# A change to a kernel

A Trainium2 kernel in raw Bass. Each change is traced through the code before it is run; then its result is given, and at the end why.

## The inputs

From the reference program:

~~~python
kernel_name = 'mk_adaln_d2_jaxref_r8_89d2e4'
~~~

The reference program's inputs, by name, type and shape:

~~~text
L0_attn_inputs: float32 [1, 2048, 128]
L0_attn_WQ: float32 [128, 128]
L0_attn_WK: float32 [128, 128]
L0_attn_WV: float32 [128, 128]
L0_ffn_Wr: float32 [128, 16]
L0_ffn_br: float32 [16]
L0_ffn_W1: float32 [16, 128, 512]
L0_ffn_b1: float32 [16, 512]
L0_ffn_W2: float32 [16, 512, 128]
L0_ffn_b2: float32 [16, 128]
L0_c: float32 [1, 128]
L0_wmod: float32 [128, 768]
L1_attn_W_qkvb: float32 [3088, 128]
L1_attn_W_o: float32 [128, 1024]
L1_attn_ln_g: float32 [128]
L1_attn_ln_b: float32 [128]
L1_ffn_gate_w: float32 [128, 16]
L1_ffn_gate_b: float32 [16]
L1_ffn_w1: float32 [16, 128, 176]
L1_ffn_b1: float32 [16, 176]
L1_ffn_w3: float32 [16, 128, 176]
L1_ffn_b3: float32 [16, 176]
L1_ffn_w2: float32 [16, 176, 128]
L1_ffn_b2: float32 [16, 128]
L1_ffn_sw1: float32 [128, 352]
L1_ffn_sb1: float32 [352]
L1_ffn_sw3: float32 [128, 352]
L1_ffn_sb3: float32 [352]
L1_ffn_sw2: float32 [352, 128]
L1_ffn_sb2: float32 [128]
L1_c: float32 [1, 128]
L1_wmod: float32 [128, 768]
~~~

## The kernel

This version passes the check below. Parts that the changes do not touch are left out, as marked.

~~~python
import functools
from contextlib import ExitStack
import concourse.bass as bass
from concourse import mybir
ALU = mybir.AluOpType
ACT = mybir.ActivationFunctionType
AX_X = mybir.AxisListType.X
F32 = mybir.dt.float32
BF16 = mybir.dt.bfloat16
I32 = mybir.dt.int32
U32 = mybir.dt.uint32
P = 128
# ... lines 13 to 17 left out
def settle(eng, passed):
    eng.sem_inc(passed, 1)
# ... lines 20 to 34 left out
def run_unrolled(n, ring, work, steps=None):
    deepest = max(lag for lag, _ in work)
    for s in range(n + deepest if steps is None else steps):
        for lag, stage in work:
            if 0 <= s - lag < n:
                stage(s - lag, (s - lag) % ring, (s - lag) // ring)
# ... lines 41 to 54 left out
def run_slots(eng, n, ring, work, look_up=None):
    deepest = max(lag for lag, _ in work)
    entries = [None] * n
# ... lines 58 to 66 left out
def build(nc, x, WQ, WK, WV, Wr0, br0, W1, b1, W2, b2, c01, wmod0, wmod1,
          WqkvbT, WoT, ln_g, ln_b, Wr1, br1, w1, b1e, w3, b3e, w2, b2e,
          sw1, sb1, sw3, sb3, sw2, sb2, out):
    T, D = x.shape
    NT = T // P
    E = Wr0.shape[1]
    H0 = W1.shape[2]
    C0 = H0 // P
    H1 = w1.shape[2]
    K1 = H1 // 2
    HS = sw1.shape[1]
    SC = [(a, min(P, HS - a)) for a in range(0, HS, P)]
    NH = 16
    DH = (WqkvbT.shape[1] - NH) // (3 * NH)
    HD = NH * DH
# ... lines 82 to 84 left out
    TOPK = 2
    NX = 16
# ... lines 87 to 95 left out
    with ExitStack() as ctx:
        def sb(name, shape, dt=F32):
            return ctx.enter_context(nc.sbuf_tensor(name, shape, dt))
        def sem(name):
            return ctx.enter_context(nc.semaphore(name))
# ... lines 101 to 103 left out
        big = sb("big", [P, 2 * E * H0])
# ... lines 105 to 107 left out
        o13, o2, ob = 0, 2 * E * H1, 2 * E * H1 + 2 * E * D
        w13s = big[:, o13:o13 + 2 * E * H1]
        w2s = big[0:K1, o2:o2 + 2 * E * D]
        bias_big = sb("bias_big", [P, 2 * E * H1])
# ... lines 112 to 117 left out
        Wo = late[:, 3 * HD + NH:4 * HD + NH].rearrange("p (c d) -> p c d", c=HD // P)
        lnB = late[:, 4 * HD + NH:4 * HD + NH + 2 * D].rearrange("p (k d) -> p k d", k=2)
# ... lines 120 to 123 left out
        sw2s = sb("sw2s", [P, len(SC), D])
        sb13 = sb("sb13", [P, 2, len(SC)])
        cT = sb("cT", [P, 2])
        ident = sb("ident", [P, P])
        band = sb("band", [P, WIN])
        before = sb("before", [P, P], BF16)
        ones = sb("ones", [P, P], BF16)
        zeros = sb("zeros", [P, RW])
        result_row = sb("result_row", [P, NT, TOPK], I32)
        expert_id = sb("expert_id", [P, E])
# ... lines 134 to 139 stand in the diff
        gB = sb("gB", [P, 2, 2, D])
        gates = sb("gates", [P, NT, TOPK])
        lnG = sb("lnG", [P, 2, D])
# ... lines 143 to 147 left out
        rows_all = sb("rows", [P, NR * TOPK * RW])
        rows = rows_all[:, :].rearrange("p (b k w) -> p b k w", b=NR, k=TOPK)
# ... lines 150 to 155 left out
        cumt = sb("cumt", [P, 3, E])
# ... lines 157 to 160 left out
        work = sb("work", [P, 7168])
# ... lines 162 to 174 left out
        free = ob + 12 * D
        ef = (work[:, 0:2 * HD], big[:, free:free + 2 * HD])
        rf = (work[:, 2 * HD:4 * HD], big[:, free + 2 * HD:free + 4 * HD])
        vc = work[:, 4 * HD:5 * HD]
        vT = work[:, 5 * HD:6 * HD]
        cent = sb("cent", [P, P])
# ... lines 181 to 187 stand in the diff
        yb = [work[:, 6784 + D * b:6784 + D * b + D] for b in range(2)]
        xgT = [work[:, 2080 + P * b:2080 + P * b + P] for b in range(2)]
        hb = [work[:, 2336 + H0 * b:2336 + H0 * (b + 1)] for b in range(2)]
        hbT = [work[:, 3360 + H0 * b:3360 + H0 * (b + 1)] for b in range(2)]
        act1 = [work[:, 4384 + 176 * b:4384 + 176 * b + H1] for b in range(2)]
        sh_at = ob + 12 * D
        sh_silu = [big[:, sh_at + 512 * c:sh_at + 512 * (c + 1)] for c in range(len(SC))]
        sh_gated = [[big[:, sh_at + 512 * c:sh_at + 512 * (c + 1)]
                     for c in range(len(SC) * (1 + d), len(SC) * (2 + d))] for d in range(2)]
        last_rows = SC[-1][1]
        s_consts = sem("constants_made")
        passed = sem("passed")
        ld_silu = sem("ld_silu")
        ld_c, ld_attn, ld_router = sem("ld_c"), sem("ld_attn"), sem("ld_router")
        ld_c1 = sem("ld_c1")
        ld_x = [sem(f"ld_x{g}") for g in range(NT // 4)]
        ld_w0, ld_w1, ld_l1 = sem("ld_experts0"), sem("ld_experts1"), sem("ld_layer1")
# ... lines 205 to 231 left out
        def ln_scale(dve, n, src, t, b):
            dve.wait_ge(n["rstd"], 2 * t + 2)
            dve.tensor_scalar(n["xn"][t % len(n["xn"])], src, n["mv"][:, b, 0:1], n["r"][:, b, 1:2],
                              ALU.subtract, ALU.mult).then_inc(n["normed"], 1)
# ... lines 236 to 257 left out
                "top": sb(n + "top", [P, kept, 2, 8]),
# ... lines 259 to 266 left out
                "at": sb(n + "at", [P, NT // 2, 4], I32),
# ... lines 268 to 288 left out
        def pe_transpose(pe, r, t, b):
            pe.wait_ge(r["ln"]["normed"], t + 1)
            after(pe, r["h"], t)
            pe.transpose(r["xT_ps"], r["ln"]["xn"][t % len(r["ln"]["xn"])], ident[:, :]).then_inc(r["xT"], 1)
# ... lines 293 to 304 left out
        def pick_parts(dve, r):
# ... lines 306 to 311 left out
            def largest(t, h, g, k):
# ... lines 313 to 315 left out
                for i in range(2):
                    dve.max(r["top"][:, c, i, :], r["lg"][:, c, i, :]).then_inc(r["picked"], 1)
            def indices(t, h, g, k):
                c = g if r["layer"] else h
                lg, top, dx = r["lg"][:, c, :, :], r["top"][:, c, :, :], r["dx"][:, (2 * E + 4) * h:(2 * E + 4) * (h + 1)]
                dve.wait_ge(r["picked"], k + 3)
                settle(dve, passed)
                for i in range(2):
                    dve.max_index(r["ti"][:, h, i, :], top[:, i, :], lg[:, i, :]).then_inc(r["picked"], 1)
# ... lines 325 to 327 left out
                dve.tensor_tensor(dx[:, 0:2 * E].rearrange("p (i e) -> p i e", i=2), lg,
                                  top[:, :, 0:1].to_broadcast([P, 2, E]), ALU.subtract).then_inc(r["picked"], 1)
                dve.tensor_tensor(dx[:, 2 * E:2 * E + 4].rearrange("p (i k) -> p i k", i=2), top[:, :, 0:2],
                                  top[:, :, 0:1].to_broadcast([P, 2, 2]), ALU.subtract).then_inc(r["picked"], 1)
# ... lines 332 to 337 left out
            def both(t, h, g, k):
                dve.wait_ge(r["picked"], k + PICK[r["layer"]] - 1)
                after(dve, r["rank"], g - 1)
                dve.tensor_tensor(r["pick"][:, h, :, :], r["hot"][:, h, :, 0, :], r["hot"][:, h, :, 1, :],
                                  ALU.add).then_inc(r["picked"], 1)
# ... lines 343 to 370 left out
        def place_parts(dve, r):
            def by_expert(t, h, g, k):
                dve.wait_ge(r["rank"], g + 1)
                dve.tensor_tensor(r["rk"][:, h, :, :], r["rank_ps"],
                                  region_at[:, :].unsqueeze(1).to_broadcast([P, 2, E]),
                                  ALU.add).then_inc(r["placed"], 1)
                dve.tensor_tensor(macc[:, r["layer"], :, :], macc[:, r["layer"], :, :], r["pick"][:, h, :, :],
                                  ALU.add).then_inc(r["placed"], 1)
            def chosen(t, h, g, k):
                dve.wait_ge(r["placed"], k + 1)
                dve.tensor_tensor(r["sel"][:, h, :, :, :], r["hot"][:, h, :, :, :],
                                  r["rk"][:, h, :, :].unsqueeze(2).to_broadcast([P, 2, 2, E]),
                                  ALU.mult).then_inc(r["placed"], 1)
# ... lines 384 to 387 left out
                dve.reduce_sum(r["se"][:, 0, 2 * h:2 * h + 2], r["ex"][:, c:c + 2 * E].rearrange("p (i e) -> p i e", i=2),
                               AX_X).then_inc(r["gated"], 1)
            def summed(t, h, g, k):
                dve.wait_ge(r["placed"], k + 3)
                dve.reduce_max(r["at"][:, g, :],
                               r["sel"][:, h, :, :, :].rearrange("p i k e -> p (i k) e"), AX_X).then_inc(r["placed"], 1)
# ... lines 394 to 397 left out
            def stored(t, h, g, k):
                dve.wait_ge(r["gated"], GATE * g + 2)
                c = (2 * E + 4) * h + 2 * E
                dve.tensor_tensor(rows0[:, t - 1:t + 1, :, D + 1],
                                  r["ex"][:, c:c + 4].rearrange("p (i k) -> p i k", i=2),
                                  r["se"][:, 1, 2 * h:2 * h + 2].unsqueeze(2).to_broadcast([P, 2, 2]),
                                  ALU.mult).then_inc(r["gated"], 1)
            return [of_group(part, RANK) for part in (by_expert, chosen, summed, stored)]
        def pool_double(pool, r, t, b):
# ... lines 407 to 410 left out
            pool.tensor_copy(rows[:, a, :, D:D + 1].rearrange("p k a -> p (k a)").bitcast(I32),
                             result_row[:, bass.ds(t, 1), :].rearrange("p a k -> p (a k)")).then_inc(r["doubled"], 1)
# ... lines 413 to 435 left out
        b_q, b_qT, b_s, b_sm = sem("b_q"), sem("b_qT"), sem("b_scores"), sem("b_masked")
        b_nm, b_p, b_pT, b_pTc = sem("b_negmax"), sem("b_exp"), sem("b_pT"), sem("b_pTc")
        b_o, b_inv, b_x = sem("b_out"), sem("b_inverse"), sem("b_x")
# ... lines 439 to 444 stand in the diff
        e_yb = sem("e_biased_result")
        e_xT, e_xTc, e_h, e_hb, e_hT, e_hTc, e_o, e_yo = (
            sem("e_xT"), sem("e_xTc"), sem("e_hidden"), sem("e_hb"), sem("e_hT"), sem("e_hTc"),
            sem("e_out"), sem("e_yo"))
        e_silu, e_act = sem("e_silu"), sem("e_act")
        d_x = sem("d_x")
        d_g = [sem(f"d_results{h}") for h in range(2)]
        d_xT, d_h, d_q, d_k, d_v, d_b = sem("d_xT"), sem("d_h"), sem("d_q"), sem("d_k"), sem("d_v"), sem("d_beta")
# ... lines 453 to 455 left out
        d_vT, d_vTc, d_o, d_y = sem("d_vT"), sem("d_vTc"), sem("d_out"), sem("d_y")
        f_one = sem("f_bias_rows")
        f_h, f_a, f_g, f_o, f_x = (sem("f_hidden"), sem("f_act"), sem("f_gated"), sem("f_out"),
# ... lines 459 to 475 stand in the diff
            return look_up
        def uses(b):
            return len(range(b, SLOTS, NX))
        def hidden_half(b, c):
            return bank[:, 1 + 2 * (2 * c // C0) + b % 2, (c % (C0 // 2)) * P:(c % (C0 // 2) + 1) * P]
        def landed(l, t):
            return 32 * (t // NX) if l == 0 else 32 * uses(t % NX) + 16 * (t // NX)
        def moved(l, t):
            return 16 * (l * uses(t % NX) + t // NX)
        def all_row(ap, n):
            return ap.rearrange("(a n) -> a n", a=1).to_broadcast([P, n])
        def xt(t):
            return xres[:, bass.ds(t * D, D)]
        block = ctx.enter_context(nc.Block())
        @block.sync
        def _(sp):
            sp.dma_start(cT[:, :], c01).then_inc(ld_silu, 16)
            for g in range(NT // 4):
                sp.dma_start(xres[:, 4 * g * D:4 * (g + 1) * D].rearrange("p (t d) -> p t d", d=D),
                             x[4 * g * P:4 * (g + 1) * P, :].rearrange("(t p) d -> p t d", p=P)).then_inc(ld_x[g], 16)
# ... lines 496 to 507 left out
            def load_layer1():
                sp.dma_start(Wqkvb[:, :], WqkvbT).then_inc(ld_l1, 16)
                sp.dma_start(Wo[:, :, :], WoT.rearrange("(c p) d -> p c d", p=P)).then_inc(ld_l1, 16)
                for k, w in enumerate((ln_g, ln_b)):
                    sp.dma_start(lnB[:, k, :], all_row(w, D)).then_inc(ld_l1, 16)
                for k, (w, b) in enumerate(((sw1, sb1), (sw3, sb3))):
                    sp.dma_start(sw13[:, k, :], w).then_inc(ld_l1, 16)
                    for c, (a, m) in enumerate(SC):
                        sp.dma_start(sb13[0:m, k, c:c + 1], b[a:a + m].rearrange("(p a) -> p a", a=1)).then_inc(ld_l1, 16)
                for c, (a, m) in enumerate(SC):
                    sp.dma_start(sw2s[0:m, c, :], sw2[a:a + m, :]).then_inc(ld_l1, 16)
                a, m = SC[-1]
                sp.dma_start(sw2s[m:m + 1, len(SC) - 1, :], sb2.rearrange("(a n) -> a n", a=1)).then_inc(ld_l1, 16)
            for l in range(2):
# ... lines 522 to 531 left out
                def load(t, b, q, row):
# ... lines 533 to 537 left out
                    sp.dma_start(xg[b], xs[l][bass.ds(row, P), :]).then_inc(e_x[b], 16)
                def load_expert(t):
# ... lines 540 to 542 left out
                    sp.dma_start(w1r[t % NW].rearrange("p (a h) -> p a h", a=1),
                                 W1[bass.ds(e, 1), :, :].rearrange("e d h -> d e h")).then_inc(e_x[t % NX], 16)
                place = table(mybir.EngineType.SP, tbl, 0, ROWS - P)
                if l == 0:
# ... lines 547 to 550 left out
                    for s in range(SLOTS + NW):
                        if s < SLOTS:
                            load(s, s % NX, s // NX, place(s, 1)[0])
                        if LEAD <= s < NW:
                            load_expert(s)
                        if s >= 2 * NW:
                            load_expert(s - NW)
                    load_layer1()
# ... lines 559 to 566 stand in the diff
                    bv = bias_big[:, 0:2 * E * H1].rearrange("p (e k h) -> p e k h", e=E, k=2)
                    for k, (w, bias) in enumerate(((w1, b1e), (w3, b3e))):
                        sp.dma_start(w13v[:, e, k, :], w[e, :, :].rearrange("e d h -> d e h")).then_inc(ld_w1, 16)
                        sp.dma_start(bv[:, e, k, :], bias[e, :].rearrange("(a e) h -> a e h", a=1)
                                     .to_broadcast([P, 1, H1])).then_inc(ld_w1, 16)
                    sp.dma_start(w2s.rearrange("p (e c d) -> p e c d", e=E, c=2)[:, e, :, :],
                                 w2[e, :, :].rearrange("e (c p) d -> p e c d", p=K1)).then_inc(ld_w1, 16)
                    sp.dma_start(b2B[:, :].rearrange("p (e d) -> p e d", e=E)[:, e, :],
                                 b2e[e, :].rearrange("(a e) d -> a e d", a=1).to_broadcast([P, 1, D])).then_inc(ld_w1, 16)
                def results(t, b, q):
                    if b % 2:
                        return
# ... lines 579 to 593 stand in the diff
                                     pair_rows(1, 2 * h)).then_inc(g_g[h], 16)
                    for h in range(NT // 2):
                        sp.wait_ge(g_x, 2 * h + 2)
                        sp.dma_start(out[2 * h * P:2 * (h + 1) * P, :].rearrange("(a p) d -> p a d", a=2),
# ... lines 598 to 603 stand in the diff
            pool.memset(eps[:, :], EPS)
            pool.memset(ones[:, :], 1.0)
            pool.memset(macc[:, :, :, :], 0.0)
            pool.memset(hT[:, 0:BAND], 0.0)
# ... lines 608 to 614 left out
            pool.iota(result_row[:, :, :], [[TOPK * P, NT], [1, TOPK]], base=0, channel_multiplier=TOPK)
            pool.memset(ident[:, :], 0.0)
            pool.memset(band[:, :], 1.0)
            pool.memset(before[:, :], 1.0)
# ... lines 619 to 624 stand in the diff
            pool.affine_select(out=ident[:, :], in_=ident[:, :], compare_op=ALU.not_equal, fill=1.0, base=0,
                               pattern=[[1, P]], channel_multiplier=-1)
            pool.affine_select(out=band[:, :], in_=band[:, :], compare_op=ALU.is_ge, fill=0.0, base=0,
                               pattern=[[1, WIN]], channel_multiplier=-1)
            pool.memset(zeros[:, D:D + 1].bitcast(I32), NOWHERE)
            pool.affine_select(out=before[:, :], in_=before[:, :], compare_op=ALU.is_ge, fill=0.0, base=-1,
                               pattern=[[1, P]], channel_multiplier=-1)
            pool.affine_select(out=upto[:, :], in_=upto[:, :], compare_op=ALU.is_ge, fill=0.0, base=0,
                               pattern=[[1, E]], channel_multiplier=-1).then_inc(s_consts, 1)
            pool.wait_ge(s_consts, 2)
            pool.affine_select(out=band[:, :], in_=band[:, :], compare_op=ALU.is_ge, fill=0.0, base=2 * BAND - 1,
                               pattern=[[-1, WIN]], channel_multiplier=1).then_inc(s_consts, 1)
# ... lines 637 to 666 left out
            def scatter_results(l):
                def stage(t, b, q, e):
                    pool.wait_ge(e_yo, l * SLOTS + t + 1)
                    pool.indirect_dma_start(ys[l], bass.IndirectOffsetOnAxis(xg[b][:, D:D + 1].bitcast(I32), 0),
                                            yo[b], None,
                                            bounds_check=TOPK * T - 1, oob_is_err=False).then_inc(e_y[b], 16)
                return stage
            run_slots(pool, SLOTS, NX, [(0, scatter_results(0))])
            def add_results(t, b, q):
# ... lines 676 to 682 stand in the diff
                pool.tensor_tensor(rf[b % 2][:, 0:HD], f[:, 0:HD], f[:, HD:2 * HD], ALU.mult).then_inc(d_qk, 1)
            def residual(t, b, q):
                pool.wait_ge(ln4["normed"], t + 1)
                pool.tensor_tensor(ya[b], ln4["xn"][b], lnG[:, 0, :], ALU.mult).then_inc(d_y, 1)
                pool.wait_ge(d_y, 3 * t + 1)
                pool.tensor_tensor(ya[b], ya[b], lnG[:, 1, :], ALU.add).then_inc(d_y, 1)
                pool.wait_ge(d_y, 3 * t + 2)
                pool.tensor_tensor(xt(t), xt(t), ya[b], ALU.add).then_inc(d_y, 1)
# ... lines 691 to 708 left out
        def _(act):
            act.dma_start(wmod[:, 0, :], wmod0).then_inc(ld_c, 16)
            act.preload_act_table_set("natural_log_exp_and_others")
            for k, w in ((1, WK), (2, WV)):
                act.dma_start(Wa[:, k, :], w).then_inc(ld_attn, 16)
            act.wait_ge(ld_silu, 16)
            act.activation(sc[:, 0, :], cT[:, :], ACT.Exp, scale=-1.0).then_inc(s_silu_act, 1)
            act.dma_start(wmod[:, 1, :], wmod1).then_inc(ld_c1, 16)
            act.dma_start(Wa[:, 0, :], WQ).then_inc(ld_attn, 16)
# ... lines 718 to 773 left out
            def relu(t, b, q, e):
                act.wait_ge(e_h, t + 1)
                after(act, e_o, t - 1)
                for c in range(C0 // 2):
                    last = act.activation(hbT[b % 2][:, c * P:(c + 1) * P], hidden_half(b, c), ACT.Relu,
                                          bias=b1c[:, bass.ds(e * C0 + c, 1)])
                last.then_inc(e_hTc, 1)
            zero_rows(act, mybir.EngineType.Activation, 0, E // 2, E // 2)
            act.wait_ge(s_mod_ready, 5)
            run_slots(act, SLOTS, NX, [(0, tokens(0, router0["ss"])), (0, None), (1, relu)],
                      table(mybir.EngineType.Activation, tbl, P, E - 1))
            def hidden1(t, b, q):
                act.wait_ge(d_xT, t + 1)
                after(act, d_o, t - 3)
                act.activation(h3T[b], turned1, ACT.Identity,
                               bias=mcol[:, 1, 0:1], scale=mcol[:, 1, 1:2]).then_inc(d_h, 1)
            def negatives(k, ready, bk):
                def stage(t, b, q):
                    act.wait_ge(ready, t + 1)
                    after(act, d_sum, DS * (t - 2) + 6)
                    act.activation(rf[b % 2][:, k * HD:(k + 1) * HD], bank[:, bk:bk + 2, :].rearrange("p a n -> p (a n)"),
# ... lines 795 to 836 left out
            def shared_silu(t):
                for c, (a, m) in enumerate(SC):
# ... lines 839 to 841 left out
                    else:
                        act.wait_ge(f_h, 2 * (len(SC) * t + c) + 1)
                        act.wait_ge(f_g, len(SC) * t + c + 1)
                        act.activation(sh_silu[c][0:m, :], bank[0:m, 2 * c, :], ACT.Silu,
                                       bias=sb13[0:m, 0, c:c + 1]).then_inc(f_a, 1)
            def ones_row(d):
                act.copy(sh_gated[d][-1][last_rows:last_rows + 1, :].rearrange("p (a n) -> p a n", n=P),
                         ones[last_rows:last_rows + 1, :].unsqueeze(1).to_broadcast([1, 512 // P, P])).then_inc(f_one, 1)
# ... lines 850 to 871 left out
            def silu(t, b, q, e):
                act.wait_ge(e_hb, SLOTS + t + 1)
                after(act, e_hT, t - 1)
                act.activation(act1[b % 2], hb[b % 2][:, 0:H1], ACT.Silu).then_inc(e_silu, 1)
# ... lines 876 to 884 left out
        def _(dve):
            steps = [0]
            def link(ins):
                steps[0] += 1
                ins.then_inc(s_silu, 1)
                dve.wait_ge(s_silu, steps[0])
# ... lines 891 to 894 left out
            dve.tensor_copy(siluB[:, :, :], sc[:, 3, :].unsqueeze(2).to_broadcast([P, 2, P])).then_inc(s_mod_used, 1)
            def stats(g):
                dve.wait_ge(ld_x[g], 16)
                settle(dve, passed)
                for t in range(4 * g, 4 * g + 4):
                    dve.bn_stats(stats1[:, t, :], xt(t)).then_inc(a_st, 1)
# ... lines 901 to 905 left out
            def columns(l):
                cols = bank[:, (7, 2)[l], 4 * l:4 * l + 4].rearrange("p (k i) -> p k i", k=2)
                mcols = mcol[:, l, :].rearrange("p (k i) -> p k i", k=2)
                dve.tensor_scalar(mcols[:, :, 0], cols[:, :, 0], 1.0, None, ALU.mult).then_inc(s_mod_ready, 1)
                dve.tensor_scalar(mcols[:, :, 1], cols[:, :, 1], 1.0, None, ALU.add).then_inc(s_mod_ready, 1)
# ... lines 911 to 924 left out
            def last_values():
                dve.wait_ge(a_vp, NT // 4 + 1)
                dve.tensor_tensor(V[0:2 * BAND, NT, 0:D], bank[0:2 * BAND, 2, 0:D],
                                  gB[0:2 * BAND, 0, 0, :], ALU.mult).then_inc(a_v, 1)
            def scaled(g):
                dve.wait_ge(a_rstd, 2 * g + 2)
                after(dve, a_xT, g - 1)
                for t in range(4 * g, 4 * g + 4):
                    dve.tensor_scalar(xn1[:, t % 8, :], xt(t), mv1[:, t, 0:1], r1[:, 1, t:t + 1],
                                      ALU.subtract, ALU.mult).then_inc(a_n, 1)
# ... lines 935 to 950 left out
            def block_sums(g):
                n = 8 + (g == NT // 4 - 1)
                dve.wait_ge(a_h, g + 1)
                dve.reduce_sum(hblk[:, 8 * g:8 * g + n],
                               hT[:, 512 * g:512 * g + 2 * BAND * n].rearrange("p (j n) -> p j n", n=2 * BAND),
                               AX_X).then_inc(a_hs, 1)
            for g in range(NT // 4):
                block_sums(g)
            def window_sums():
                dve.wait_ge(a_hs, NT // 4)
                dve.reduce_sum(htot[:, :], hblk[:, :], AX_X).then_inc(a_hs, 1)
                even = hblk[:, 0:2 * NT].rearrange("p (t k) -> p t k", k=2)
                dve.tensor_tensor(hwin[:, 0, :], even[:, :, 0], even[:, :, 1], ALU.add).then_inc(a_hs, 1)
                dve.wait_ge(a_hs, NT // 4 + 2)
                dve.scalar_tensor_tensor(hwin[:, 1, :], hwin[:, 0, :], htot[:, :],
                                         hblk[:, 1:2 * NT + 1].rearrange("p (t k) -> p t k", k=2)[:, :, 1],
                                         ALU.subtract, ALU.add).then_inc(a_hs, 1)
            dve.wait_ge(s_consts, 3)
            def outside_rows(g):
# ... lines 970 to 974 left out
                dve.scalar_tensor_tensor(ends_of[half][2 * BAND:2 * BAND + 1, 4 * (g % 2):4 * (g % 2) + 4, 0:D],
                                         bank[2 * BAND:2 * BAND + 1, (6, 7, 2, 2)[g], :].rearrange("p (i n) -> p i n", i=4),
                                         -1.0, gB[2 * BAND:2 * BAND + 1, 0, 0, :].unsqueeze(1).to_broadcast([1, 4, D]),
                                         ALU.mult, ALU.mult).then_inc(a_wr, 1)
# ... lines 979 to 994 left out
            def masked(t, b, q):
# ... lines 996 to 998 left out
                dve.tensor_tensor_reduce(sm[:, b % 2, 0:WIN], bank[:, 1, 0:WIN], band[:, :],
                                         float(D) ** -0.5, 0.0, ALU.mult, ALU.max, st6[:, 0, b:b + 1]).then_inc(b_sm, 1)
            def negated(t, b, q):
                dve.wait_ge(b_sm, t + 1)
                dve.tensor_scalar(st6[:, 2, b:b + 1], st6[:, 0, b:b + 1], -1.0, None, ALU.mult).then_inc(b_nm, 1)
# ... lines 1004 to 1006 left out
            def add_attended(t, b, q):
                dve.wait_ge(b_inv, t + 1)
                dve.scalar_tensor_tensor(xt(t), bank[:, 4, 0:D], st6[:, 1, b:b + 1], xt(t),
                                         ALU.mult, ALU.add).then_inc(b_x, 1)
# ... lines 1011 to 1015 left out
            def norm2(t, b, q):
                dve.wait_ge(ln2["rstd"], 2 * t + 2)
                dve.tensor_scalar(rows0[:, t, :, 0:D], xt(t).unsqueeze(1).to_broadcast([P, TOPK, D]),
                                  ln2["mv"][:, b, 0:1], ln2["r"][:, b, 1:2],
                                  ALU.subtract, ALU.mult).then_inc(ln2["normed"], 1)
            picks, places = pick_parts(dve, router0), place_parts(dve, router0)
# ... lines 1022 to 1036 left out
            def places_of_slots(l):
                step = functools.partial(table_step, l)
                dve.wait_ge(t_cum, l + 1)
                step(4, dve.tensor_copy(cumt[:, 0, :], cumulated))
                step(5, dve.tensor_scalar(cumt[:, 1, :], cumt[:, 0, :], slot_id[:, :], None, ALU.is_le))
                step(6, dve.tensor_tensor(cumt[:, 2, :], cumt[:, 0, :], cumt[:, 1, :], ALU.mult))
                step(7, dve.reduce_sum(sl[:, 0:1], cumt[:, 1, :], AX_X))
                step(8, dve.reduce_max(sl[:, 1:2], cumt[:, 2, :], AX_X))
                step(9, dve.tensor_scalar(sl[:, 2:3], sl[:, 1:2], slot_id[:, :], -float(P), ALU.subtract, ALU.mult))
                step(10, dve.scalar_tensor_tensor(slot_vals[:, 0:1], sl[:, 0:1], float(REGION), sl[:, 2:3],
                                                  ALU.mult, ALU.add))
                step(11, dve.tensor_scalar(slot_vals[:, 1:2], sl[:, 0:1], float(E - 1), None, ALU.min))
            def slots_as_row(l):
# ... lines 1050 to 1058 stand in the diff
                for c in range(C0 // 2, C0):
                    last = dve.tensor_scalar(hbT[b % 2][:, c * P:(c + 1) * P], hidden_half(b, c),
                                             b1c[:, bass.ds(e * C0 + c, 1)], 0.0, ALU.add, ALU.max)
                last.then_inc(e_hb, 1)
            def biased(t, b, q, e):
                dve.wait_ge(e_h, SLOTS + t + 1)
                after(dve, e_act, t - 1)
                dve.tensor_tensor(hb[b % 2][:, 0:2 * H1], bank[:, 1 + b % 2, 0:2 * H1],
                                  bias_big[:, bass.ds(e * 2 * H1, 2 * H1)], ALU.add).then_inc(e_hb, 1)
            def result(t, b, q, e):
                dve.wait_ge(e_o, t + 1)
                after(dve, e_yo, t - 1)
                dve.tensor_tensor(yb[b % 2], bank[:, 5 + b % 2, 0:D], b2B[:, bass.ds(e * D, D)],
                                  ALU.add).then_inc(e_yb, 1)
            def gated_result(t, b, q, e):
                dve.wait_ge(e_yb, t + 1)
                after(dve, e_y[b], moved(0, t))
                dve.scalar_tensor_tensor(yo[b], yb[b % 2], xg[b][:, D + 1:D + 2], gB[:, 0, 1, :],
                                         ALU.mult, ALU.mult).then_inc(e_yo, 1)
            dve.wait_ge(s_mod, 4)
            dve.tensor_copy(b1c[:, :], bank[:, 3, 0:E * C0]).then_inc(s_mod_ready, 1)
            dve.wait_ge(ld_w0, 32 + 16 * E)
# ... lines 1081 to 1096 stand in the diff
            def feature(k):
                def stage(t, b, q):
                    dve.wait_ge(d_e, 4 * t + 2 * k + 2)
                    dve.scalar_tensor_tensor(ef[b % 2][:, k * HD:(k + 1) * HD],
                                             bank[:, 2 * k:2 * k + 2, :].rearrange("p a n -> p (a n)"), 0.0,
                                             ef[b % 2][:, k * HD:(k + 1) * HD], ALU.max, ALU.add).then_inc(d_f, 1)
                return stage
            def feature_sums(t, b, q):
                dve.wait_ge(d_f, 2 * t + 2)
                dve.reduce_sum(qk_sums[:, :, :], ef[b % 2].rearrange("p (k h d) -> p k h d", k=2, h=NH), AX_X).then_inc(d_sum, 1)
            def sums_product(t, b, q):
                dve.wait_ge(d_sum, DS * t + 1)
                dve.tensor_tensor(sums[:, 1, :], qk_sums[:, 0, :], qk_sums[:, 1, :], ALU.mult).then_inc(d_sum, 1)
# ... lines 1110 to 1117 left out
            def sigmoid(t, b, q):
                dve.wait_ge(d_sum, DS * t + 4)
                dve.tensor_tensor(sums[:, 4, :], sums[:, 3, :], eb[:, b % 2, 2, :], ALU.mult).then_inc(d_sum, 1)
            def qk_reduced(t, b, q):
                dve.wait_ge(d_qk, t + 1)
                dve.reduce_sum(sums[:, 0, :], rf[b % 2][:, 0:HD].rearrange("p (h d) -> p h d", h=NH), AX_X).then_inc(d_sum, 1)
            def coefficient(t, b, q):
                dve.wait_ge(d_sum, DS * t + 6)
                dve.scalar_tensor_tensor(sums[:, 5, :], sums[:, 0, :], float(DH) ** -0.5, sums[:, 4, :],
                                         ALU.mult, ALU.mult).then_inc(d_sum, 1)
            def weighted(t, b, q):
# ... lines 1129 to 1132 left out
                for k in range(2):
                    n = NH // 2
                    dve.tensor_tensor(vc[:, k * 512:(k + 1) * 512].rearrange("p (h d) -> p h d", h=n),
                                      bank[:, 4 + k, :].rearrange("p (h d) -> p h d", h=n),
                                      sums[:, 5, k * n:(k + 1) * n].unsqueeze(2).to_broadcast([P, n, DH]),
                                      ALU.mult).then_inc(d_sum, 1)
# ... lines 1139 to 1146 left out
            def scale3(t, b, q):
                after(dve, d_xT, t - 1)
                ln_scale(dve, ln3, xt(t), t, b)
            def moments5(t, b, q):
                ln_moments(dve, ln5, t, b)
            picks, places = pick_parts(dve, router1), place_parts(dve, router1)
            run_unrolled(NT, 4, [
                (3, sigmoid_inverse), (3, sigmoid), (3, qk_reduced), (5, moments5), (3, coefficient), (1, scale3),
# ... lines 1155 to 1161 stand in the diff
                dve.tensor_scalar(sh_gated[0][c][0:m, :], bank[0:m, 2 * c + 1, :], sb13[0:m, 1, c:c + 1], None,
                                  ALU.add).then_inc(f_g, 1)
            def shared_gate(t, c):
                m = SC[c][1]
                dve.wait_ge(f_a, len(SC) * (t + 1) + c + 1)
                if t == 0:
                    dve.wait_ge(f_g, c + 1)
                    dve.tensor_tensor(sh_gated[0][c][0:m, :], sh_gated[0][c][0:m, :], sh_silu[c][0:m, :],
                                      ALU.mult).then_inc(f_g, 1)
                else:
                    after(dve, f_o, t - 1)
                    dve.wait_ge(f_h, 2 * (len(SC) * t + c) + 2)
                    dve.scalar_tensor_tensor(sh_gated[t % 2][c][0:m, :], bank[0:m, 2 * c + 1, :], sb13[0:m, 1, c:c + 1],
                                             sh_silu[c][0:m, :], ALU.add, ALU.mult).then_inc(f_g, 1)
            def shared_add(t):
                dve.wait_ge(f_o, t + 1)
                xi = xres[:, t * 512:(t + 1) * 512]
                dve.tensor_tensor(xi, xi, bank[:, 6, :], ALU.add).then_inc(f_x, 1)
# ... lines 1180 to 1211 left out
            for c in range(len(SC)):
                shared_gate(1, c)
            tiles_of_experts(1)
            shared_add(0)
            places_of_slots(1)
# ... lines 1217 to 1222 stand in the diff
            shared_add(2)
            gate_differences()
            shared_add(3)
            dve.wait_ge(ld_w1, 96 * E)
            def result1(t, b, q, e):
                dve.wait_ge(e_o, SLOTS + t + 1)
                after(dve, e_yo, SLOTS + t - 1)
                dve.tensor_tensor(yb[b % 2], bank[:, 5 + b % 2, 0:D], b2B[:, bass.ds(e * D, D)],
                                  ALU.add).then_inc(e_yb, 1)
            def scaled_result1(t, b, q, e):
                dve.wait_ge(e_yb, SLOTS + t + 1)
                after(dve, e_y[b], moved(1, t))
                dve.tensor_tensor(yo[b], yb[b % 2], gB[:, 1, 1, :], ALU.mult).then_inc(e_yo, 1)
            def gated(t, b, q, e):
                dve.wait_ge(e_silu, t + 1)
                dve.tensor_tensor(act1[b % 2], act1[b % 2], hb[b % 2][:, H1:2 * H1], ALU.mult).then_inc(e_act, 1)
# ... lines 1239 to 1242 left out
            dve.reduce_sum(router1["se"][:, 0, :], ex1, AX_X).then_inc(router1["gated"], 1)
# ... lines 1244 to 1246 left out
            dve.tensor_tensor(gates[:, :, :], top_ex, router1["se"][:, 1, :].unsqueeze(2).to_broadcast([P, NT, TOPK]),
                              ALU.mult).then_inc(router1["gated"], 1)
            dve.wait_ge(router1["gated"], 5)
            def add_result(t, k):
                y = y_all[:, (2 * t + k) * D:(2 * t + k + 1) * D]
# ... lines 1252 to 1258 stand in the diff
                    dve.wait_ge(g_first, t + 1)
                    add_result(t, 1)
        @block.tensor
        def _(pe):
            pe.wait_ge(s_mod_used, 1)
            pe.wait_ge(ld_c, 16)
# ... lines 1265 to 1296 left out
            pe.wait_ge(ld_attn, 48)
# ... lines 1298 to 1305 left out
            def beside(s):
# ... lines 1307 to 1341 left out
                elif s == 12:
                    pe.wait_ge(a_wr, 6)
                    pe.wait_ge(ld_c1, 16)
# ... lines 1345 to 1582 left out
def kernel(**inputs):
# ... lines 1584 to 1587 left out
    T, D = a["L0_attn_inputs"].shape[1:]
    NH, DH = 16, 64
# ... lines 1590 to 1615 left out
~~~

## The check

Each version is built for the chip and then run in the instruction-level simulator with its race detector on. The run must end, and the outputs must be finite and agree with the reference within bounds. A version can fail by a data race, a semaphore race, a deadlock, NaN or inf, wrong values, a read of memory that it has not written, or a refusal by the build. The simulator fills memory that was never written with NaN and refuses most reads of bytes that still belong to an earlier tile. The race detector takes semaphore waits and drains, with what follows from them, as order. Queue order serves between TensorE's matmuls and transposes, except in the row-tile case below; on another engine it does not order a compute instruction's write after an earlier compute instruction's read, whatever the distance. It also counts as data races, when nothing orders them, two engines on one PSUM bank and 32-partition quadrant, reads included; two matmuls from different row tiles of one tiling mode into one bank and quadrant; and two Pool instructions in which different Q7 cores both read or both write the same 16 partitions, the cores being counted from each operand's start partition. A wait on an engine's compute instruction covers its earlier compute instructions. Most reads of SBUF or PSUM bytes last written under another tensor's name are refused, padding included.

## Change 1, to the kernel above

~~~diff
--- before.py
+++ after.py
@@ -134,6 +134,9 @@
         region_at = sb("region_at", [P, E])
         upto = sb("upto", [E, E])
         slot_id = sb("slot_id", [P, 1])
+        round_up = sb("round_up", [1, NX])
+        real_tiles = sb("real_tiles", [1, 2, NX], I32)
+        real_moved = sb("real_moved", [1, NX], I32)
         eps = sb("eps", [P, 1])
         sc = sb("sc", [P, 6, 2])
         mcol = sb("mcol", [P, 2, 4])
@@ -181,7 +184,9 @@
         wo_sums = sb("wo_sums", [P, HD // P])
         h3T = [work[:, 6 * HD + P * b:6 * HD + P * b + P] for b in range(4)]
         yg = [big[:, ob + 2 * D * b:ob + 2 * D * (b + 1)] for b in range(4)]
-        y_all = big[:, 0:2 * NT * D]
+        at_end = 2 * E * H1 - 8 * D
+        yg_first = bias_big[:, at_end:at_end + 8 * D]
+        y_all = big[:, ob:ob + 2 * NT * D]
         ya = [big[:, ob + 8 * D + D * b:ob + 8 * D + D * (b + 1)] for b in range(4)]
         xg = [work[:, RW * b:RW * b + RW] for b in range(NX)]
         yo = [work[:, 4736 + D * b:4736 + D * b + D] for b in range(NX)]
@@ -439,6 +444,7 @@
         t_cnt, t_dve, t_cum, t_val, t_ready = (sem("t_counts"), sem("t_dve"), sem("t_cumulated"),
                                                sem("t_values"), sem("t_ready"))
         t_counted = sem("t_counted")
+        t_real = sem("t_real_moved")
         z_sent = sem("zero_rows_sent")
         e_x = [sem(f"e_x{b}") for b in range(NX)]
         e_y = [sem(f"e_y{b}") for b in range(NX)]
@@ -459,17 +465,18 @@
                                         sem("f_x"))
         g_first = sem("g_first_added")
         g_x, g_st = sem("g_x"), sem("g_stored")
-        g_g = e_x[:NT // 2]
+        g_g = ld_x + [ld_c, ld_c1, ld_silu, ld_attn]
+        loads_made = [16] * (NT // 2 - 1) + [48]
         def zero_rows(eng, engine, l, first, count):
             eng.wait_ge(t_counted, l + 1)
             for a in range(first, first + count, 8):
                 n = table(engine, counts, 0, T)(a, 8)
                 for i in range(8):
                     eng.dma_start(xs[l][bass.ds(n[i] + (a + i) * REGION, P), :], zeros[:, :]).then_inc(z_sent, 16)
-        def table(engine, entries, at, top):
+        def table(engine, entries, at, top, least=0):
             def look_up(t, count):
                 _, values = nc.values_load_multi_w_load_instructions(
-                    entries[0:1, bass.ds(t + at, count)], engines=[engine], min_val=0, max_val=top,
+                    entries[0:1, bass.ds(t + at, count)], engines=[engine], min_val=least, max_val=top,
                     skip_runtime_bounds_check_because="experts are made with a minimum against E - 1, rows and "
                                                       "counts come from the counts of at most T tokens")
                 return values
@@ -559,8 +566,12 @@
                 else:
                     rows_written()
                     run_slots(sp, SLOTS, NX, [(0, None), (0, load)], place)
-                for b in range(NX):
-                    sp.wait_ge(e_y[b], 16 * (l + 1) * uses(b))
+                def wait_real_results():
+                    sp.wait_ge(t_real, 3 * (l + 1))
+                    for a in range(0, NX, 8):
+                        n = table(mybir.EngineType.SP, real_moved, 0, 16 * uses(0), 32)(a, 8)
+                        for b in range(a, a + 8):
+                            sp.wait_ge(e_y[b], n[b - a] + 16 * l * uses(b))
                 def weights1(t, b, q):
                     e = bass.ds(t, 1)
                     w13v = w13s.rearrange("p (e k h) -> p e k h", e=E, k=2)
@@ -579,15 +590,22 @@
                     if not (isinstance(t, int) and t < 4):
                         sp.wait_ge(d_x, 2 * (t - 2))
                         settle(sp, passed)
-                    sp.dma_start(big[:, ob + 2 * D * b:ob + 2 * D * (b + 2)].rearrange("p (a e) -> p a e", a=2),
-                                 pair_rows(0, t)).then_inc(d_g[b // 2], 16)
+                    to = yg_first[:, 2 * D * b:2 * D * (b + 2)] if t < 4 else big[:, ob + 2 * D * b:ob + 2 * D * (b + 2)]
+                    sp.dma_start(to.rearrange("p (a e) -> p a e", a=2), pair_rows(0, t)).then_inc(d_g[b // 2], 16)
                 def pair_rows(l, t):
                     return (ys[l].rearrange("(n k) d -> n (k d)", k=TOPK)[bass.ds(t * P, 2 * P), :]
                             .rearrange("(a p) e -> p a e", a=2))
+                wait_real_results()
                 if l == 0:
+                    results(0, 0, 0)
+                    results(2, 2, 0)
                     sp.wait_ge(e_o, SLOTS)
                     sp.wait_ge(e_yo, SLOTS)
-                    run_unrolled(NT, 4, [(0, results), (2, weights1)])
+                    for t in range(NT + 2):
+                        if 4 <= t < NT:
+                            results(t, t % 4, t // 4)
+                        if t >= 2:
+                            weights1(t - 2, 0, 0)
                 else:
                     for h in range(NT // 2):
                         sp.dma_start(y_all[:, 4 * D * h:4 * D * (h + 1)].rearrange("p (a e) -> p a e", a=2),
@@ -598,6 +616,8 @@
                                      xres[:, 2 * h * D:2 * (h + 1) * D].rearrange("p (a d) -> p a d", a=2)
                                      ).then_inc(g_st, 16)
             sp.wait_ge(g_st, 16 * (NT // 2))
+            for b in range(NX):
+                sp.wait_ge(e_y[b], 32 * uses(b))
         @block.gpsimd
         def _(pool):
             pool.memset(zeros[:, :], 0.0)
@@ -619,6 +639,7 @@
             pool.memset(upto[:, :], 1.0)
             pool.iota(expert_id[:, :], [[1, E]], base=0, channel_multiplier=0, allow_small_or_imprecise_dtypes=True)
             pool.iota(region_at[:, :], [[REGION, E]], base=0, channel_multiplier=0, allow_small_or_imprecise_dtypes=True)
+            pool.iota(round_up[:, :], [[-1, NX]], base=NX - 1, channel_multiplier=0, allow_small_or_imprecise_dtypes=True)
             pool.iota(slot_id[:, :], [[0, 1]], base=0, channel_multiplier=1,
                       allow_small_or_imprecise_dtypes=True).then_inc(s_consts, 1)
             pool.wait_ge(s_consts, 1)
@@ -676,7 +697,8 @@
                 pool.wait_ge(d_g[b // 2], 16 * (q + 1))
                 for k in range(TOPK):
                     after(pool, d_x, 2 * t + k)
-                    pool.tensor_tensor(xt(t), xt(t), yg[b][:, k * D:(k + 1) * D], ALU.add).then_inc(d_x, 1)
+                    y = yg_first[:, 2 * D * b:2 * D * (b + 1)] if t < 4 else yg[b]
+                    pool.tensor_tensor(xt(t), xt(t), y[:, k * D:(k + 1) * D], ALU.add).then_inc(d_x, 1)
             def product(t, b, q):
                 pool.wait_ge(d_f, 2 * t + 2)
                 f = ef[b % 2]
@@ -1050,9 +1072,17 @@
                 dve.wait_ge(t_val, l + 1)
                 dve.tensor_scalar(tbl[:, :], value_row, float(DUMMY), None, ALU.min).then_inc(t_ready, 1)
                 dve.wait_ge(t_ready, l + 1)
+            def moved_by_real_slots(l):
+                dve.tensor_scalar(real_tiles[:, 0, :], round_up[:, :], cumt[0:1, 0, E - 1:E], None, ALU.add).then_inc(t_real, 1)
+                dve.wait_ge(t_real, 3 * l + 1)
+                dve.tensor_scalar(real_tiles[:, 1, :], real_tiles[:, 0, :], 4, None, ALU.logical_shift_right
+                                  ).then_inc(t_real, 1)
+                dve.wait_ge(t_real, 3 * l + 2)
+                dve.tensor_scalar(real_moved[:, :], real_tiles[:, 1, :], 4, None, ALU.logical_shift_left).then_inc(t_real, 1)
             tiles_of_experts(0)
             places_of_slots(0)
             slots_as_row(0)
+            moved_by_real_slots(0)
             def relu_half(t, b, q, e):
                 dve.wait_ge(e_h, t + 1)
                 after(dve, e_o, t - 1)
@@ -1081,16 +1111,19 @@
             dve.wait_ge(s_mod_ready, 5)
             experts = table(mybir.EngineType.DVE, tbl, P, E - 1)
             run_slots(dve, SLOTS, NX, [(3, result), (0, None), (3, gated_result), (1, relu_half)], experts)
-            dve.wait_ge(ld_l1, 16 * (4 + 2 * (1 + len(SC)) + len(SC) + 1))
-            for k in range(2):
-                link(dve.tensor_tensor(lnG[:, k, :], lnB[:, k, :], gB[:, 1, 0, :], ALU.mult))
-            link(dve.tensor_scalar(cent[:, :], ident[:, :], -1.0 / D, None, ALU.add))
-            link(dve.reduce_sum(wo_sums[:, :], Wo[:, :, :], AX_X))
-            link(dve.scalar_tensor_tensor(Wo[:, :, :], wo_sums[:, :].unsqueeze(2).to_broadcast([P, HD // P, D]), -1.0 / D,
-                                          Wo[:, :, :], ALU.mult, ALU.add))
-            for c, (a, m) in enumerate(SC):
-                m += c == len(SC) - 1
-                link(dve.tensor_tensor(sw2s[0:m, c, :], sw2s[0:m, c, :], gB[0:m, 1, 1, :], ALU.mult))
+            def layer1_constants(t, b, q):
+                if t != 1:
+                    return
+                dve.wait_ge(ld_l1, 16 * (4 + 2 * (1 + len(SC)) + len(SC) + 1))
+                for k in range(2):
+                    link(dve.tensor_tensor(lnG[:, k, :], lnB[:, k, :], gB[:, 1, 0, :], ALU.mult))
+                link(dve.tensor_scalar(cent[:, :], ident[:, :], -1.0 / D, None, ALU.add))
+                link(dve.reduce_sum(wo_sums[:, :], Wo[:, :, :], AX_X))
+                link(dve.scalar_tensor_tensor(Wo[:, :, :], wo_sums[:, :].unsqueeze(2).to_broadcast([P, HD // P, D]), -1.0 / D,
+                                              Wo[:, :, :], ALU.mult, ALU.add))
+                for c, (a, m) in enumerate(SC):
+                    m += c == len(SC) - 1
+                    link(dve.tensor_tensor(sw2s[0:m, c, :], sw2s[0:m, c, :], gB[0:m, 1, 1, :], ALU.mult))
             def measure3(t, b, q):
                 dve.wait_ge(d_x, 2 * t + 2)
                 ln_stats(dve, ln3, xt(t), t, b)
@@ -1155,7 +1188,7 @@
                 (3, weighted), (7, places[0]), (2, feature(0)), (5, norm5), (0, measure3), (6, picks[0]),
                 (7, places[1]), (4, measure5), (0, moments3), (6, picks[1]), (7, places[2]), (2, feature(1)),
                 (2, feature_sums), (6, picks[2]), (2, sums_product), (6, picks[3]), (2, sigmoid_product),
-                (6, picks[4])], NT + 3)
+                (6, picks[4]), (0, layer1_constants)], NT + 3)
             def shared_kept(c):
                 m = SC[c][1]
                 dve.wait_ge(f_h, 2 * c + 2)
@@ -1217,6 +1250,7 @@
             for c in range(len(SC)):
                 shared_gate(2, c)
             slots_as_row(1)
+            moved_by_real_slots(1)
             shared_add(1)
             for c in range(len(SC)):
                 shared_gate(3, c)
@@ -1252,7 +1286,7 @@
                 dve.scalar_tensor_tensor(xt(t), y, gates[:, t, k:k + 1], xt(t),
                                          ALU.mult, ALU.add).then_inc((g_first, g_x)[k], 1)
             for h in range(NT // 2):
-                dve.wait_ge(g_g[h], 16 * (3 * uses(h) + 1))
+                dve.wait_ge(g_g[h], loads_made[h] + 16)
                 for t in (2 * h, 2 * h + 1):
                     add_result(t, 0)
                 for t in (2 * h, 2 * h + 1):
~~~

### Trace

1. The hunks in order.
 - New SBUF tiles `round_up` (F32), `real_tiles` and `real_moved` (I32), all on one partition.
 - `yg_first` is the last 8*D columns of `bias_big`; `y_all` moves from `big[:, 0:]` to `big[:, ob:]`.
 - New semaphore `t_real`.
 - `g_g` becomes `ld_x` plus `ld_c, ld_c1, ld_silu, ld_attn`, with `loads_made`; `table` gains `least`.
 - SP's full wait on `e_y[b]` becomes `wait_real_results`, with counts read from `real_moved`.
 - `results` for t < 4 goes to `yg_first`, and two of those loads precede the waits on `e_o` and `e_yo`.
 - A full `e_y` wait stands at the end of SP.
 - Pool adds an iota, and `add_results` picks its source.
 - DVE adds `moved_by_real_slots` twice.
 - `layer1_constants` moves into the pipeline at t = 1, and the final wait becomes `loads_made[h] + 16`.

2. Is the count right? `round_up` holds 15-b. Adding `cumt[0:1, 0, E - 1:E]`, the total of real tiles, and shifting right by 4 gives the uses of buffer b among real slots; shifting left by 4 gives 16 per use. With 40 real tiles, b=0 gives 55>>4 = 3, so 48; b=7 gives 48>>4 = 3; b=8 gives 47>>4 = 2, so 32. Slots 8 and 24 are those two. Correct.

3. Does `least=32` hold? The four-entry tuple indexed by g gives NT=16, so there are 4096 token choices and at least 32 tiles of 128. Every buffer has at least two real uses.

4. Are the three DVE instructions legal and ordered? The first has an F32 input and pointer scalar and writes I32. The shifts work on I32 with an immediate; the Trainium skill's page on DVE scalar operands says bit operations on a 32-bit lane are exact. Waits at 3l+1 and 3l+2 separate them. In layer 1 the first write of `real_tiles[:, 0, :]` follows a reader already covered by `t_real` 2; the write of `real_tiles[:, 1, :]` follows the wait for 4, which covers layer 0's third. `cumt` is read by an instruction covered by `t_real` 1 before layer 1 rewrites it. SP's layer 0 read of `real_moved` precedes its result loads, which reach DVE through `d_g` and `d_x`. `round_up` is made before the iota that increments `s_consts`, and DVE waits for 3. Closed.

5. Can a later scatter meet an `e_y[b]` wait early? `gated_result` has `after(dve, e_y[b], moved(0, t))`. For t=40, b=8 it needs 32, so the third scatter is issued only after the two real ones have landed. A wait for 32 cannot be filled by the third. No semaphore race.

6. Are the borrowed semaphores at the stated values? `ld_x` has 16 each, `ld_attn` has WK, WV and WQ, 48, and `ld_silu` and `ld_c1` show one load each. `ld_c` shows one; other increments would be in left-out lines. Each then gets one more 16, matching `loads_made[h] + 16`.

7. `yg_first` against `weights1`: the tail of `bias_big` belongs to the last experts. With E no more than 16 and 2*H1 at most 352, 1024 columns touch about the last three. For E=16, `weights1(12)` is issued at loop t=14, after `results(14)` waited for `d_x` 24, past the 8 increments of the first four tiles. `results(4)` waits for `d_x` 4, so the second use of `d_g[0]` follows the first one's consumption. If anything occupied the tail in layer 0, it is in left-out lines.

8. `y_all` at `ob`: dummy slots of layer 1 may still be multiplying with `w13s` and `w2s`, which lie below `ob`. The shared expert's buffers above are finished by the chain through `f_o` into DVE's later work. 4096 columns from `ob` stay within `big` if H0 is 512, as the spacing of `hb` and `hbT` suggests.

9. `layer1_constants` runs at the end of step 1. `residual` waits on `ln4["normed"]`; `weighted` is at lag 3, so a product with `Wo` comes after. The same number of `link` increments is made. PE's use of `cent` is left out.

10. What did the removed wait protect besides `ys`? In layer 0 it waited for every scatter, dummies included, before any result load. Those scatters read `xg[b][:, D:D + 1]` and `yo[b]` in `work`. Suppose 40 real tiles and SLOTS above 40. Slot 40 uses b=8: `xg[8]` begins at `RW*8`, past 1024, and `yo[8]` is `work[:, 5760:5888]`. Nothing in `wait_real_results` covers its third increment.

11. Who overwrites those columns next? `ef[0]` is `work[:, 0:2048]` with HD=1024, `vT` is 5120:6144 and `h3T` starts at 6144. `hidden1` writes `h3T[b]` after `d_xT` and `d_o`; `yo[11]` is 6144:6272, exactly `h3T[0]`. The chain behind `d_xT` is `ln3`, `d_x`, Pool's adds. Those adds follow the dummy scatters in Pool's queue, so the scatters are issued, but not complete.

12. Does issue suffice? The Trainium skill's DMA page says only the full completion count shows that a DMA has finished, and queue placement is no substitute. The waits on `e_yo` and `e_o` prove that `yo` was written and PE is done, not that the scatter has read it. `after(dve, e_y[b], moved(1, t))` comes only in layer 1's expert phase, and the new wait at SP's end is later still. Left-out lines 691-708 and 795-836 could hold a wait, but the old code needed none there.

13. Could the dummy scatter touch nothing? Its rows point at NOWHERE and `oob_is_err=False` drops them, so `ys[0]` gets no write and `yo` rows might not be fetched. The offset column is still read, and the source operand names the whole of `yo[b]`. If the reads count only at issue on Pool, the `d_x` chain would order them; that is the one way through.

14. Forecast: arithmetic, `e_y` thresholds and the moved result buffers hold. The fault met first is the reuse of `work` by layer 1's attention, `h3T[0]` over `yo[11]` or `ef[0]` over the later `xg` buffers, while layer 0's dummy scatters have no waited completion. A data race is expected, with some doubt over how dropped rows are counted and whether dummies exist for this input.

Verdict before the run: it fails with a data race (chance of passing: 45 in 100).

### Result

The version failed with a data race.

~~~text
RaceCondition: Single-core race (core 0)
WRITE(work) without proper synchronization with prior op READ(work) that updates e_y11 to 48, but this WRITE only waited on e_y11 >= 32. The prior op is SDMA packets on SWDGE queue 0 (qPoolDynamic) engines 0,1,2,3,4,5,6,7,8,9,10,11,12,13,14,15 (#75 on engine 0).
Prior Instruction I-2453 :  PL DMACopy out=[dt.float32@results_0_set:[[128, 4096], [1, 128]]] in=[dt.float32@work_set+6144:[[7168, 128], [1, 128]], dt.int32@work_set+1558:[[7168, 128], [1, 1]], R[Pool_val_4095_2451]] queue=qPoolDynamic mode=Copy oob_is_err=False cce_op=AluOpType.bypass single_packet=False ant_dge_precooked=False  update:S[e_y11]+=16
Current Instruction I-4477 : ACT Activation wait:S[d_xT]>=1 out=[dt.float32@work_set+6144:[[7168, 128], [1, 128]]] in=[dt.float32@bank_set+3584:[[4096, 128], [1, 128]], dt.float32@mcol_set+4:[[8, 128], [1, 1]], dt.float32@mcol_set+5:[[8, 128], [1, 1]], 0] func=ActivationFunctionType.Identity  update:S[d_h]++1
~~~

## Trying a fix

Steps 10 to 12 found it: I-2453 is buffer 11's third scatter, raising `e_y11` to 48 and reading `yo[11]` at work+6144; I-4477 is `hidden1` writing `h3T[0]` there, covered only to 32. Pool must wait for every layer 0 scatter before its adds release layer 1.

~~~diff
--- before.py
+++ after.py
@@ -694,4 +694,6 @@
                 return stage
             run_slots(pool, SLOTS, NX, [(0, scatter_results(0))])
+            for b in range(NX):
+                pool.wait_ge(e_y[b], 16 * uses(b))
             def add_results(t, b, q):
                 pool.wait_ge(d_g[b // 2], 16 * (q + 1))
~~~

The printed layer 1 writers of `work` follow `d_x`, so all should inherit Pool's full waits, while SP's early result loads stay. Every counted scatter is already issued, so no deadlock arises; layer 1 scatters follow `moved(1, t)`, which orders their increments after the counted ones. Remaining risk is a hidden second fault: PE's unprinted use of `cent` and `Wo` after `layer1_constants` moved, or layer 1's `y_all` placement. Chance of passing: 77 in 100.

The patched version ran through, but was refused by a rule of the check.

~~~text
loaded_wait: it waits on a semaphore against a value that is loaded from memory and that nothing bounds; a chip waits for ever on a negative one: load it with value_load(min_val=, max_val=), which asserts them, or wait against max(value, 0): ['SP_tmp_2007', 'SP_tmp_2010', 'SP_tmp_2013', 'SP_tmp_2016', 'SP_tmp_2019', 'SP_tmp_2022', 'SP_tmp_2025', 'SP_tmp_2028', 'SP_tmp_2048', 'SP_tmp_2051', 'SP_tmp_2054', 'SP_tmp_2057', 'SP_tmp_2060', 'SP_
~~~

### A second try, on top of the first

The first try's cause was right: the race on `work` is gone, and the version ran through. A second fault now shows, a rule against waits on unbounded loaded values. The printed names are registers of SP; the list is cut after `SP_tmp_2060`. The printed SP lines that wait on a loaded value are in `wait_real_results`: NX = 16 waits in each of two layers, added by change 1. Their counts come through `table`, which passes min_val=32 and max_val, but also `skip_runtime_bounds_check_because`, so likely nothing asserts the bounds. Its reason names experts, rows and counts, not these values. A repair has to assert the range. Loading each count with `value_load`, as the message asks, does so at the wait and leaves the loads that only form addresses as they are. Pool's added waits use constants.

~~~diff
--- before.py
+++ after.py
@@ -569,8 +569,7 @@
                 def wait_real_results():
                     sp.wait_ge(t_real, 3 * (l + 1))
-                    for a in range(0, NX, 8):
-                        n = table(mybir.EngineType.SP, real_moved, 0, 16 * uses(0), 32)(a, 8)
-                        for b in range(a, a + 8):
-                            sp.wait_ge(e_y[b], n[b - a] + 16 * l * uses(b))
+                    for b in range(NX):
+                        n = sp.value_load(real_moved[0:1, b:b + 1], min_val=32, max_val=16 * uses(0))
+                        sp.wait_ge(e_y[b], n + 16 * l * uses(b))
                 def weights1(t, b, q):
                     e = bass.ds(t, 1)
~~~

Each count is asserted to lie from 32 to `16 * uses(0)` before SP waits on it; at least 32 real tiles give each buffer two uses, and real tiles cannot exceed SLOTS, so the assertion should hold. Order and thresholds stay as in the run that went through. The risks are the form of the `value_load` call on `sp`, which no printed line uses, and the registers taken by 32 separate loads. Chance of passing: 72 in 100.

The patched version passed the check.

The run confirms both hunks together; the patched version was not run on a chip. Pool's waits cure the race. They also hold back Pool's adds, which do not touch `work`, and give up their overlap with the dummy scatters; DVE's `measure3` at t = 0 looks like a narrower place. The early result loads stay. `value_load` adds the bounds that the rule asks for, and leaves the `least` argument of `table` without a printed user. The second hunk changes no threshold and no order: by steps 2 and 3 the counts are never negative, so it answers the rule and mends no fault that this input would meet. Asserting the range was also not the only repair, since the message allows a wait against `max(value, 0)` as well. That real tiles stay within SLOTS rests on left-out lines.

## Why change 1 failed

The deciding rule, from the check and the Trainium skill's DMA page, is that a DMA is finished only at its full completion count; issue order on Pool is not enough. Before the change, `sp.wait_ge(e_y[b], 16 * (l + 1) * uses(b))` stood ahead of SP's result loads, so everything that followed from `d_g` and `d_x` came after all of layer 0's scatters.

The second rule is the check's own: a wait against a value loaded from memory needs a bound on that value, since a chip waits for ever on a negative one. The removed wait used constants and never met it.

Harm on a chip is not run and unclear. The overlap is real, but a dummy slot's rows are meant to be out of bounds and dropped, so overwritten `yo[11]` values may reach nothing.

The trace in hindsight. Steps 10 to 12 decided the race: the removed wait, the exact overlap of `yo[11]` with `h3T[0]`, and the lack of a completion in the `d_xT` chain.

Step 13's way out, that the reads might count only at issue, is closed by the race message: the checker does not end the read at the scatter's issue, and here the write was covered only to `e_y11` 32, not 48. The doubt whether dummy slots exist beyond the awaited counts is settled for buffer 11, and so is step 12's doubt about waits in left-out lines, for this pair.

Step 3 reasoned well about the least value, but no step asked whether anything asserts that bound where SP waits on it. That was the second fault. Steps 7 and 8 rested on guesses for E and H0, and steps 6 and 9 on left-out lines; the pass of the patched version speaks for their conclusions, since it keeps those parts of the change.

To carry over. When a full DMA wait is narrowed to the transfers whose results are needed, check every later write over the source and offset buffers of the transfers left out, and every later access to their destinations, since issue alone does not end their reads and writes either. When the narrowed count is loaded from memory, give it an asserted bound before waiting on it, or wait against `max(value, 0)`.
